# A change to a kernel

A Trainium2 kernel in Tile for eight cores. Each change is traced through the code before it is run; then its result is given, and at the end why.

## The inputs

From the reference program:

~~~python
kernel_name = 'mk_prb_d1_jaxref_r8_678f8f'
_drawn_inputs = setup_float32
def setup_float32(seed: int=0):
    np.random.seed(seed)
    _w = jnp.asarray
    def _L0_attn_setup():
        import jax, jax.numpy as jnp
        import numpy as np
        B, T, H = (4, 512, 256)
        G_EPS = 0.5
        LN_EPS = 1e-05
        INIT_STD = 0.02
        def _g_log(x):
            return jnp.where(x >= 0, jnp.log(jax.nn.relu(x) + G_EPS), -jax.nn.softplus(-x))
        key = jax.random.key(0)
        ks = jax.random.split(key, 4)
        return {'hidden_states': jax.random.normal(ks[0], (B, T, H), jnp.float32), 'W_z': jax.random.normal(ks[1], (H, H), jnp.float32) * INIT_STD, 'b_z': jnp.zeros((H,), jnp.float32), 'W_h': jax.random.normal(ks[2], (H, H), jnp.float32) * INIT_STD, 'b_h': jnp.zeros((H,), jnp.float32), 'ln_w': jnp.ones((H,), jnp.float32), 'ln_b': jnp.zeros((H,), jnp.float32), 'h0': jax.random.normal(ks[3], (H,), jnp.float32) * INIT_STD}
    _L0_attn_in = _L0_attn_setup()
    def _L0_ffn_setup():
        import jax, jax.numpy as jnp
        import numpy as np
        NUM_EXPERTS = 8
        TOP_K = 2
        HIDDEN = 256
        FFN = 704
        BATCH, SEQ = (2, 128)
        key = jax.random.key(0)
        ks = jax.random.split(key, 5)
        scale = 0.02
        hidden_states = jax.random.normal(ks[0], (BATCH, SEQ, HIDDEN), dtype=jnp.float32)
        w_gate = jax.random.normal(ks[1], (NUM_EXPERTS, HIDDEN), dtype=jnp.float32) * scale
        w1 = jax.random.normal(ks[2], (NUM_EXPERTS, FFN, HIDDEN), dtype=jnp.float32) * scale
        w2 = jax.random.normal(ks[3], (NUM_EXPERTS, HIDDEN, FFN), dtype=jnp.float32) * scale
        w3 = jax.random.normal(ks[4], (NUM_EXPERTS, FFN, HIDDEN), dtype=jnp.float32) * scale
        return {'hidden_states': hidden_states, 'w_gate': w_gate, 'w1': w1, 'w2': w2, 'w3': w3}
    _L0_ffn_in = _L0_ffn_setup()
    _d = {'L0_attn_hidden_states': _L0_attn_in['hidden_states'], 'L0_attn_W_z': _L0_attn_in['W_z'], 'L0_attn_b_z': _L0_attn_in['b_z'], 'L0_attn_W_h': _L0_attn_in['W_h'], 'L0_attn_b_h': _L0_attn_in['b_h'], 'L0_attn_ln_w': _L0_attn_in['ln_w'], 'L0_attn_ln_b': _L0_attn_in['ln_b'], 'L0_attn_h0': _L0_attn_in['h0'], 'L0_ffn_w_gate': _L0_ffn_in['w_gate'], 'L0_ffn_w1': _L0_ffn_in['w1'], 'L0_ffn_w2': _L0_ffn_in['w2'], 'L0_ffn_w3': _L0_ffn_in['w3']}
    _x0 = _d['L0_attn_hidden_states']
    _d['L0_attn_hidden_states'] = jax.random.normal(jax.random.fold_in(jax.random.key(0), 1), (2, 1024, 256), dtype=_x0.dtype)
    del _x0
    return _d
def setup_float32(seed=0):
    import zlib
    import numpy as np
    out = dict(_drawn_inputs(seed))
    spreads = {'L0_attn_b_z': (0.0, 1.18),
     'L0_attn_b_h': (0.0, 0.939),
     'L0_attn_ln_w': (1.0, 0.2),
     'L0_attn_ln_b': (0.0, 0.389)}
    factors = {'L0_attn_h0': 64.0,
     'L0_ffn_w_gate': 6.286,
     'L0_ffn_w1': 5.52,
     'L0_ffn_w2': 5.451,
     'L0_ffn_w3': 5.452,
     'L0_attn_W_h': 6.592}
    for name, (base, spread) in spreads.items():
        noise = np.random.default_rng([zlib.crc32(name.encode()), seed]).standard_normal(out[name].shape)
        drawn = base * np.exp(spread * noise) if base else spread * noise
        out[name] = jnp.asarray(drawn.astype(out[name].dtype))
    for name, factor in factors.items():
        out[name] = (out[name] * factor).astype(out[name].dtype)
    return out
def setup_inputs():
    return {k: jnp.asarray(v).astype(jnp.bfloat16) for k, v in setup_float32(0).items()}
~~~

## The kernel

This version passes the check below.

~~~python
import numpy as np
import concourse.bass as bass
from concourse import mybir
from contextlib import ExitStack
G = [list(range(8))]
C = 96
NTOT = 2 * 1025 * 256
BF = mybir.dt.bfloat16
F32 = mybir.dt.float32
U32 = mybir.dt.uint32
A = mybir.AluOpType
AF = mybir.ActivationFunctionType
AX = mybir.AxisListType
ET = mybir.EngineType
LNEXP = "natural_log_exp_and_others"
SILU = "silu_and_others"
def input_shard_spec():
    return {"L0_attn_hidden_states": (("core_a",), ("core_b", "hbm"), None)}
def kernel(tc, ins, outs):
    nc = tc.nc
    V, S, PE, GP, SY = nc.vector, nc.scalar, nc.tensor, nc.gpsimd, nc.sync
    x = ins["L0_attn_hidden_states"]
    out = outs[0]
    with ExitStack() as ctx:
        wk = ctx.enter_context(tc.sbuf_pool(name="wk", bufs=1))
        gp = ctx.enter_context(tc.sbuf_pool(name="gp", bufs=4))
        ps_l = ctx.enter_context(tc.psum_pool(name="ps_l", bufs=1))
        ps_b = ctx.enter_context(tc.psum_pool(name="ps_b", bufs=7))
        ctx.enter_context(tc.manual_schedule())
        def T(shape, dt, name):
            return wk.tile(shape, dt, name=name)
        def pb(shape, dt=F32):
            return ps_b.tile(shape, dt, name="pb")
        xt = T([128, 2, 256], BF, "xt")
        S.dma_start(out=xt[:], in_=x[0].rearrange("(n p) d -> p n d", p=128))
        S.preload_act_table_set(LNEXP)
        xT = T([128, 2, 256], BF, "xT")
        SY.dma_start_transpose(out=xT[:], in_=x[0])
        wg = T([128, 256], BF, "wg")
        brow = T([128, 2, 256], BF, "brow")
        epsc = T([128, 1], F32, "epsc")
        onesb = T([128, 256], BF, "onesb")
        V.memset(onesb[:], 1.0)
        V.memset(wg[:], 0.0)
        V.memset(brow[:], 0.0)
        V.memset(epsc[:], 1e-5)
        S.dma_start(out=wg[0:8, :], in_=ins["L0_ffn_w_gate"][:, :])
        wz = T([128, 2, 256], BF, "wz")
        wh = T([128, 2, 256], BF, "wh")
        S.dma_start(out=wz[:], in_=ins["L0_attn_W_z"][:, :].rearrange("(h p) d -> p h d", p=128))
        S.dma_start(out=wh[:], in_=ins["L0_attn_W_h"][:, :].rearrange("(h p) d -> p h d", p=128))
        SY.dma_start(out=brow[0:1, 0, :], in_=ins["L0_attn_b_z"][:].unsqueeze(0))
        SY.dma_start(out=brow[0:1, 1, :], in_=ins["L0_attn_b_h"][:].unsqueeze(0))
        pid = SY.partition_id()
        w1, w2, w3 = ins["L0_ffn_w1"], ins["L0_ffn_w2"], ins["L0_ffn_w3"]
        mine = lambda w: w[bass.ds(pid, 1), :, :].rearrange("a r c -> (a r) c")
        wa = T([128, 2, 2, 704], BF, "wa")
        wb = T([128, 6, 256], BF, "wb")
        SY.dma_start_transpose(out=wa[:, :, 0, :], in_=mine(w3))
        SY.dma_start_transpose(out=wa[:, :, 1, :], in_=mine(w1))
        SY.dma_start_transpose(out=wb[:, 0:5, :], in_=mine(w2)[:, 0:640])
        SY.dma_start_transpose(out=wb[:, 5:6, :], in_=mine(w2)[:, 576:704])
        h0 = T([128, 2], BF, "h0")
        SY.dma_start(out=h0[:], in_=ins["L0_attn_h0"][:].rearrange("(h p) -> p h", p=128))
        tab = np.full((8, 9), -1e30, np.float32)
        tab[:, 8] = 0.0
        for r in range(8):
            for q in range(8):
                if q // 4 == r // 4 and q < r:
                    tab[r, q] = 0.0
        table = nc.inline_tensor(tab, name="carry_mask")
        cmask = T([128, 9], F32, "cmask")
        SY.dma_start(out=cmask[:], in_=table[bass.ds(pid, 1), :].to_broadcast([128, 9]))
        lnw = T([128, 256], BF, "lnw")
        lnb = T([128, 256], BF, "lnb")
        SY.dma_start(out=lnw[:], in_=ins["L0_attn_ln_w"][:].unsqueeze(0).to_broadcast([128, 256]))
        SY.dma_start(out=lnb[:], in_=ins["L0_attn_ln_b"][:].unsqueeze(0).to_broadcast([128, 256]))
        onesf = T([128, 256], F32, "onesf")
        onesn = T([128, 128], F32, "onesn")
        ident = T([128, 128], BF, "ident")
        identf = T([128, 128], F32, "identf")
        trin = T([128, 256], F32, "trin")
        triSf = T([128, 128], F32, "triSf")
        triS = T([128, 128], BF, "triS")
        iot = T([128, C, 8], BF, "iot")
        iota8 = T([128, 8], F32, "iota8")
        GP.affine_select(out=ident[:], in_=onesb[:, 0:128], pattern=[[-1, 128]], compare_op=A.is_equal, fill=0.0, base=0, channel_multiplier=1)
        GP.affine_select(out=triS[:], in_=onesb[:, 0:128], pattern=[[1, 128]], compare_op=A.is_gt, fill=0.0, base=0, channel_multiplier=-1)
        GP.iota(out=iota8[:], pattern=[[1, 8]], base=0, channel_multiplier=0, allow_small_or_imprecise_dtypes=True)
        GP.iota(out=iot[:], pattern=[[1, C], [0, 8]], base=1, channel_multiplier=0, allow_small_or_imprecise_dtypes=True)
        GP.memset(onesf[:], 1.0)
        GP.affine_select(out=triSf[:], in_=onesf[:, 0:128], pattern=[[1, 128]], compare_op=A.is_gt, fill=0.0, base=0, channel_multiplier=-1)
        GP.memset(trin[:], -1.0)
        GP.affine_select(out=trin[:, 0:128], in_=trin[:, 0:128], pattern=[[1, 128]], compare_op=A.is_ge, fill=0.0, base=0, channel_multiplier=-1)
        GP.tensor_copy(identf[:], ident[:])
        GP.memset(onesn[:], 1.0 / NTOT)
        gt = T([128, 6, 8, C], BF, "gt")
        GP.memset(gt[0:64, 5, :, :], 0.0)
        def warm(k):
            p = pb([128, 256])
            for _ in range(k):
                PE.matmul(p[:], lhsT=onesb[:, 0:128], rhs=onesb[:], start=True, stop=True)
        warm(13)
        st = T([128, 2, 6], F32, "st")
        mv = T([128, 2, 2], F32, "mv")
        for n in range(2):
            V.bn_stats(out=st[:, n, :], in_=xt[:, n, :])
        for n in range(2):
            V.bn_aggr(out=mv[:, n, :], in_=st[:, n, :])
        rstd = T([128, 2], F32, "rstd")
        S.activation(rstd[:], mv[:, :, 1], AF.Ln, bias=epsc[:])
        S.activation(rstd[:], rstd[:], AF.Exp, scale=-0.5)
        pg_ = pb([128, 2, 128], BF)
        for dk in range(2):
            PE.transpose(pg_[:, dk, :], wg[:, dk * 128 : (dk + 1) * 128], ident[:])
        wgT = T([128, 2, 8], BF, "wgT")
        V.tensor_copy(wgT[:], pg_[:, :, 0:8])
        lg = pb([128, 3, 8])
        for dk in range(2):
            PE.matmul(lg[:, 2, :], lhsT=onesb[:, 0:128], rhs=wgT[:, dk, :], start=dk == 0, stop=dk == 1)
        for n in range(2):
            for dk in range(2):
                PE.matmul(lg[:, n, :], lhsT=xT[:, dk, n * 128 : (n + 1) * 128], rhs=wgT[:, dk, :], start=dk == 0, stop=dk == 1)
        gs = T([128, 8], F32, "gs")
        xn = T([128, 2, 256], BF, "xn")
        V.tensor_copy(gs[:], lg[:, 2, :])
        for n in range(2):
            V.tensor_scalar(out=xn[:, n, :], in0=xt[:, n, :], scalar1=mv[:, n, 0:1], scalar2=rstd[:, n : n + 1], op0=A.subtract, op1=A.mult)
        def transpose4(src, name):
            p = pb([128, 2, 256], BF)
            for h in range(2):
                for dk in range(2):
                    PE.transpose(p[:, dk, h * 128 : (h + 1) * 128], src[:, h, dk * 128 : (dk + 1) * 128], ident[:])
            t = T([128, 2, 256], BF, name)
            S.copy(t[:], p[:])
            return t
        wzT = transpose4(wz, "wzT")
        kz = pb([128, 2, 256])
        kh = pb([128, 2, 256])
        pxt = pb([128, 2, 256], BF)
        for n in range(2):
            for dk in range(2):
                PE.transpose(pxt[:, dk, n * 128 : (n + 1) * 128], xn[:, n, dk * 128 : (dk + 1) * 128], ident[:])
        xnT = T([128, 2, 256], BF, "xnT")
        S.copy(xnT[:], pxt[:])
        whT = transpose4(wh, "whT")
        lo_ = T([128, 2, 8], F32, "logits")
        t8 = T([128, 2, 8], F32, "t8")
        ix = T([128, 2, 8], U32, "ix")
        ixf = T([128, 2, 2], F32, "ixf")
        m0 = T([128, 2, 8], F32, "m0")
        m1 = T([128, 2, 8], F32, "m1")
        mask = T([128, 2, 8], BF, "mask")
        dl = T([128, 2, 8], F32, "dl")
        for n in range(2):
            V.scalar_tensor_tensor(out=lo_[:, n, :], in0=gs[:], scalar=mv[:, n, 0:1], in1=lg[:, n, :], op0=A.mult, op1=A.subtract, reverse1=True)
        for n in range(2):
            V.max(out=t8[:, n, :], in_=lo_[:, n, :])
        for n in range(2):
            V.max_index(out=ix[:, n, :], in_max=t8[:, n, :], in_values=lo_[:, n, :])
        V.tensor_copy(ixf[:], ix[:, :, 0:2])
        i8b = iota8[:].unsqueeze(1).to_broadcast([128, 2, 8])
        V.tensor_tensor(out=m0[:], in0=i8b, in1=ixf[:, :, 0:1].to_broadcast([128, 2, 8]), op=A.is_equal)
        V.tensor_tensor(out=m1[:], in0=i8b, in1=ixf[:, :, 1:2].to_broadcast([128, 2, 8]), op=A.is_equal)
        V.tensor_tensor(out=mask[:], in0=m0[:], in1=m1[:], op=A.add)
        def proj(k, wT, i):
            for h in range(2):
                for dk in range(2):
                    PE.matmul(k[:, h, :], lhsT=wT[:, dk, h * 128 : (h + 1) * 128], rhs=xnT[:, dk, :], start=h == 0 and dk == 0, stop=False, skip_group_check=True)
                PE.matmul(k[:, h, :], lhsT=brow[:, i, h * 128 : (h + 1) * 128], rhs=onesb[:], start=False, stop=True, skip_group_check=True)
        proj(kz, wzT, 0)
        pos = pb([128, 2, 8])
        PE.matmul(pos[:, 0, :], lhsT=triS[:], rhs=mask[:, 0, :], start=True, stop=True)
        PE.matmul(pos[:, 1, :], lhsT=onesb[:, 0:128], rhs=mask[:, 0, :], start=True, stop=False)
        PE.matmul(pos[:, 1, :], lhsT=triS[:], rhs=mask[:, 1, :], start=False, stop=True)
        pm = T([128, 2, 8], BF, "pm")
        V.scalar_tensor_tensor(out=pm[:], in0=pos[:], scalar=1.0, in1=mask[:], op0=A.add, op1=A.mult)
        proj(kh, whT, 1)
        kzf = kz[:].rearrange("p h t -> p (h t)")
        khf = kh[:].rearrange("p h t -> p (h t)")
        P = T([128, 2, C, 8], BF, "P")
        for n in range(2):
            V.tensor_tensor(out=P[:, n, :, :], in0=iot[:], in1=pm[:, n, :].unsqueeze(1).to_broadcast([128, C, 8]), op=A.is_equal)
        wr = T([128, 2, 128], BF, "wr")
        for wi in range(2):
            GP.tensor_copy(wr[:, :, wi * 64 : wi * 64 + 64], wa[:, :, wi, 640:704])
        l = T([128, 512], F32, "l")
        S.activation(l[:], kzf, AF.Abs)
        S.activation(l[:], l[:], AF.Exp, scale=-1.0)
        S.activation(l[:], l[:], AF.Ln, bias=1.0)
        xm = T([128, 512], F32, "xm")
        rl = T([128, 512], F32, "rl")
        l2 = T([128, 512], F32, "l2")
        gv = T([128, 512], F32, "gv")
        S.activation(xm[:], khf, AF.Relu, scale=-1.0)
        S.activation(rl[:], khf, AF.Relu)
        S.activation(rl[:], rl[:], AF.Ln, bias=1.0, scale=2.0)
        sp = T([128, 2, 256], F32, "sp")
        V.scalar_tensor_tensor(out=sp[:].rearrange("p h t -> p (h t)"), in0=kzf, scalar=0.0, in1=l[:], op0=A.max, op1=A.add)
        xg = T([128, 8, 2, C], BF, "xg")
        rx = T([128, 8, 2, C], BF, "rx")
        pgs = {}
        for n in range(2):
            for c in range(2):
                for dk in range(2):
                    if n == 0:
                        pgs[c, dk] = pb([128, C // 2, 8])
                    PE.matmul(pgs[c, dk][:], lhsT=xn[:, n, dk * 128 : (dk + 1) * 128], rhs=P[:, n, c * (C // 2) : (c + 1) * (C // 2), :], start=n == 0, stop=n == 1)
        PE.matmul(kz[:, 0, :], lhsT=triSf[:], rhs=sp[:, 0, :], start=False, stop=True, skip_group_check=True)
        PE.matmul(kz[:, 1, :], lhsT=onesf[:, 0:128], rhs=sp[:, 0, :], start=False, stop=False, skip_group_check=True)
        PE.matmul(kz[:, 1, :], lhsT=triSf[:], rhs=sp[:, 1, :], start=False, stop=True, skip_group_check=True)
        for c in range(2):
            for dk in range(2):
                o = xg[:, :, dk, c * (C // 2) : (c + 1) * (C // 2)].rearrange("p e s -> p s e")
                (S.copy if c == 1 and dk == 1 else V.tensor_copy)(o, pgs[c, dk][:])
        S.activation(l2[:], xm[:], AF.Exp, scale=-1.0)
        S.activation(l2[:], l2[:], AF.Ln, bias=1.0)
        with tc.collective(replica_groups=G, shared_outs=[rx[:]], sems=1) as cc:
            i = cc.remote_dma_broadcast_einops(rx[:], xg[:], remote_sem=cc.sems[0], rearrange="R p S k f -> S p R k f")
            cc.wait_inc(cc.sems[0], i, acquire=[rx[:]])
        GP.tensor_tensor(out=gv[:], in0=rl[:], in1=xm[:], op=A.subtract)
        for h in range(2):
            GP.tensor_tensor(out=gv[:, h * 256 : (h + 1) * 256], in0=gv[:, h * 256 : (h + 1) * 256], in1=l2[:, h * 256 : (h + 1) * 256], op=A.subtract)
        g0 = T([128, 4, 2], F32, "g0")
        V.tensor_scalar(out=g0[:, 0, :], in0=h0[:], scalar1=0.0, scalar2=None, op0=A.min)
        V.tensor_scalar(out=g0[:, 1, :], in0=h0[:], scalar1=0.0, scalar2=None, op0=A.max)
        for n in range(2):
            V.tensor_scalar(out=dl[:, n, :], in0=lo_[:, n, :], scalar1=t8[:, n, 0:1], scalar2=rstd[:, n : n + 1], op0=A.subtract, op1=A.mult)
        S.activation(g0[:, 2, :], g0[:, 0, :], AF.Exp)
        S.activation(g0[:, 2, :], g0[:, 2, :], AF.Ln, bias=1.0)
        S.activation(g0[:, 1, :], g0[:, 1, :], AF.Ln, bias=1.0, scale=2.0)
        ex = T([128, 2, 8], F32, "ex")
        S.activation(ex[:], dl[:], AF.Exp)
        exm = T([128, 2, 8], F32, "exm")
        den = T([128, 2], F32, "den")
        rden = T([128, 2], F32, "rden")
        wt = T([128, 2, 8], BF, "wt")
        u = T([128, 2, 256], F32, "u")
        M = T([128, 2, 257], F32, "M")
        V.memset(M[:, :, 0:1], -1e30)
        dd = T([128, 2, 2, 256], F32, "dd")
        Ss = T([128, 2, 256], F32, "Ss")
        ag = T([128, 9, 2, 2], F32, "ag")
        le = T([128, 2, 2], F32, "le")
        V.memset(ag[:, 8, :, 1], 1.0)
        for h in range(2):
            V.tensor_tensor(out=u[:, h, :], in0=gv[:, h * 256 : (h + 1) * 256], in1=kz[:, h, :], op=A.add)
            V.tensor_tensor_scan(out=M[:, h, 1:257], data0=u[:, h, :], data1=u[:, h, :], initial=-1e30, op0=A.max, op1=A.max)
            GP.tensor_tensor(out=dd[:, h, 0, :], in0=M[:, h, 0:256], in1=M[:, h, 1:257], op=A.subtract)
            V.tensor_tensor(out=dd[:, h, 1, :], in0=u[:, h, :], in1=M[:, h, 1:257], op=A.subtract)
        lhT = ps_l.tile([128, 2, 256], F32, name="lhT")
        for n in range(2):
            PE.matmul(lhT[:, n, :], lhsT=sp[:, 0, n * 128 : (n + 1) * 128], rhs=trin[:], start=n == 0, stop=False, skip_group_check=True)
            PE.matmul(lhT[:, n, 128:256], lhsT=sp[:, 1, n * 128 : (n + 1) * 128], rhs=trin[:, 0:128], start=False, stop=False, skip_group_check=True)
        ys = T([C, 8, 256], BF, "ys")
        HA, HB = slice(0, 5), slice(5, 8)
        def g1p(rs, j):
            ps = []
            nr = rs.stop - rs.start
            for p, wi in ((0, 1), (1, 0)):
                if j == 5 and p == 1:
                    break
                pp = pb([128, nr, C])
                for dk in range(2):
                    w = wa[:, dk, wi, j * 128 : (j + 1) * 128] if j < 5 else wr[:, dk, :]
                    PE.matmul(pp[:], lhsT=w, rhs=rx[:, rs, dk, :], start=dk == 0, stop=dk == 1)
                ps.append(pp)
            o = 64 if j == 5 else 0
            p1 = ps[0][o:128]
            p3 = ps[1][:] if j < 5 else ps[0][0:64]
            return p1, p3, o, nr, rs, j
        def g1v(p1, p3, o, nr, rs, j):
            s1 = gp.tile([128, nr, C], BF, name="s1")
            S.activation(s1[o:128], p1, AF.Silu)
            V.tensor_tensor(out=gt[o:128, j, rs, :], in0=s1[o:128], in1=p3, op=A.mult)
        def g2p(rs):
            py = pb([C, len(rs), 256])
            for q, r in enumerate(rs):
                for c in range(6):
                    PE.matmul(py[:, q, :], lhsT=gt[:, c, r, :], rhs=wb[:, c, :], start=c == 0, stop=c == 5)
            return py
        def g2v(py, rs, eng):
            eng(ys[:, rs[0] : rs[-1] + 1, :], py[:])
        for h in range(2):
            S.activation(dd[:, h, :, :], dd[:, h, :, :], AF.Exp)
        S.preload_act_table_set(SILU)
        for h in range(2):
            V.tensor_tensor_scan(out=Ss[:, h, :], data0=dd[:, h, 0, :], data1=dd[:, h, 1, :], initial=0.0, op0=A.mult, op1=A.add)
            if h == 0:
                V.tensor_copy(le[:, :, 0], M[:, :, 256])
        V.tensor_copy(le[:, :, 1], Ss[:, :, 255])
        GP.tensor_tensor(out=g0[:, 0, :], in0=g0[:, 0, :], in1=g0[:, 2, :], op=A.subtract)
        GP.tensor_tensor(out=g0[:, 0, :], in0=g0[:, 0, :], in1=g0[:, 1, :], op=A.add)
        GP.tensor_copy(ag[:, 8, :, 0], g0[:, 0, :])
        with tc.collective(replica_groups=G, shared_outs=[ag[:, 0:8]], sems=1) as cc:
            i = cc.remote_dma_broadcast_einops(ag[:, 0:8], le[:], remote_sem=cc.sems[0], repeat="R p h f -> S p R h f")
            cc.wait_inc(cc.sems[0], i, acquire=[ag[:, 0:8]])
        V.tensor_tensor(out=exm[:], in0=ex[:], in1=mask[:], op=A.mult)
        V.tensor_reduce(out=den[:], in_=exm[:], axis=AX.X, op=A.add)
        V.reciprocal(rden[:], den[:])
        V.tensor_tensor(out=wt[:], in0=exm[:], in1=rden[:].unsqueeze(2).to_broadcast([128, 2, 8]), op=A.mult)
        Pw = T([128, 2, C, 8], BF, "Pw")
        def weigh(n):
            GP.tensor_tensor(out=Pw[:, n, :, :], in0=P[:, n, :, :], in1=wt[:, n, :].unsqueeze(1).to_broadcast([128, C, 8]), op=A.mult)
        weigh(0)
        for j in range(6):
            g1v(*g1p(HA, j))
        S.preload_act_table_set(LNEXP)
        cM = T([128, 2, 9], F32, "cM")
        mc = T([128, 2], F32, "mc")
        Sc = T([128, 2], F32, "Sc")
        Mn = T([128, 2, 256], F32, "Mn")
        ea = T([128, 2, 256], F32, "ea")
        eb = T([128, 2, 256], F32, "eb")
        V.tensor_tensor(out=cM[:], in0=ag[:, :, :, 0].rearrange("p r h -> p h r"), in1=cmask[:].unsqueeze(1).to_broadcast([128, 2, 9]), op=A.add)
        V.tensor_reduce(out=mc[:], in_=cM[:], axis=AX.X, op=A.max)
        for h in range(2):
            V.tensor_scalar(out=Mn[:, h, :], in0=M[:, h, 1:257], scalar1=mc[:, h : h + 1], scalar2=None, op0=A.max)
            GP.tensor_tensor(out=ea[:, h, :], in0=M[:, h, 1:257], in1=Mn[:, h, :], op=A.subtract)
        V.tensor_tensor(out=cM[:], in0=cM[:], in1=mc[:].unsqueeze(2).to_broadcast([128, 2, 9]), op=A.subtract)
        weigh(1)
        S.activation(cM[:], cM[:], AF.Exp)
        S.activation(ea[:], ea[:], AF.Exp)
        for h in range(2):
            S.activation(eb[:, h, :], Mn[:, h, :], AF.Exp, scale=-1.0, bias=mc[:, h : h + 1])
        V.tensor_tensor(out=cM[:], in0=cM[:], in1=ag[:, :, :, 1].rearrange("p r h -> p h r"), op=A.mult)
        V.tensor_reduce(out=Sc[:], in_=cM[:], axis=AX.X, op=A.add)
        V.tensor_tensor(out=Ss[:], in0=Ss[:], in1=ea[:], op=A.mult)
        for h in range(2):
            V.scalar_tensor_tensor(out=Ss[:, h, :], in0=eb[:, h, :], scalar=Sc[:, h : h + 1], in1=Ss[:, h, :], op0=A.mult, op1=A.add)
        S.activation(Ss[:], Ss[:], AF.Ln)
        q0 = g2p((0, 1))
        for n in range(2):
            for h in range(2):
                PE.matmul(lhT[:, n, h * 128 : (h + 1) * 128], lhsT=Mn[:, h, n * 128 : (n + 1) * 128], rhs=identf[:], start=False, stop=False, skip_group_check=True)
        q1 = g2p((2, 3))
        q2 = g2p((4,))
        g2v(q0, (0, 1), V.tensor_copy)
        b0 = g1p(HB, 0)
        for n in range(2):
            for h in range(2):
                PE.matmul(lhT[:, n, h * 128 : (h + 1) * 128], lhsT=Ss[:, h, n * 128 : (n + 1) * 128], rhs=identf[:], start=False, stop=True, skip_group_check=True)
        sl = T([128, 2], F32, "sl")
        sg = T([128, 9, 2], F32, "sg")
        sq0 = T([128, 2], F32, "sq0")
        junk = T([128, 512], F32, "junk")
        lhf = lhT[:].rearrange("p n f -> p (n f)")
        S.activation(junk[:], lhf, AF.Square, accum_out=sl[:, 1:2])
        V.tensor_reduce(out=sg[:, 8, 0:1], in_=g0[:, 0, :], axis=AX.X, op=A.add)
        V.tensor_tensor(out=sq0[:], in0=g0[:, 0, :], in1=g0[:, 0, :], op=A.mult)
        V.tensor_reduce(out=sg[:, 8, 1:2], in_=sq0[:], axis=AX.X, op=A.add)
        V.tensor_scalar(out=sg[:, 8, :], in0=sg[:, 8, :], scalar1=2.0, scalar2=None, op0=A.mult)
        V.tensor_reduce(out=sl[:, 0:1], in_=lhf, axis=AX.X, op=A.add)
        with tc.collective(replica_groups=G, shared_outs=[sg[:, 0:8, :]], sems=1) as cc:
            i = cc.remote_dma_broadcast_einops(sg[:, 0:8, :], sl[:], remote_sem=cc.sems[0], repeat="R p f -> S p R f")
            cc.wait_inc(cc.sems[0], i, acquire=[sg[:, 0:8, :]])
        S.preload_act_table_set(SILU)
        xnf = T([128, 2, 256], F32, "xnf")
        pre = T([128, 2, 256], F32, "pre")
        for n in range(2):
            GP.tensor_scalar(out=xnf[:, n, :], in0=xt[:, n, :], scalar1=mv[:, n, 0:1], scalar2=rstd[:, n : n + 1], op0=A.subtract, op1=A.mult)
            GP.tensor_tensor(out=pre[:, n, :], in0=xt[:, n, :], in1=lnb[:], op=A.add)
        g2v(q1, (2, 3), V.tensor_copy)
        g2v(q2, (4,), V.tensor_copy)
        PT = T([C, 2, 8, 128], BF, "PT")
        for n in range(2):
            p = pb([C, 8, 128], BF)
            for e in range(8):
                PE.transpose(p[:, e, :], Pw[:, n, :, e], ident[:])
            V.tensor_copy(PT[:, n, :, :], p[:])
        g1v(*b0)
        for j in range(1, 6):
            g1v(*g1p(HB, j))
        S.preload_act_table_set(LNEXP)
        ss = T([128, 2], F32, "ss")
        V.tensor_reduce(out=ss[:], in_=sg[:].rearrange("p r f -> p f r"), axis=AX.X, op=A.add)
        pst = pb([128, 2])
        PE.matmul(pst[:], lhsT=onesn[:], rhs=ss[:], start=True, stop=True)
        q3 = g2p((5,))
        q4 = g2p((6, 7))
        ry = T([C, 8, 256], BF, "ry")
        mm = T([128, 2], F32, "mm")
        V.tensor_copy(mm[:], pst[:])
        vv = T([128, 2], F32, "vv")
        V.scalar_tensor_tensor(out=vv[:, 0:1], in0=mm[:, 0:1], scalar=mm[:, 0:1], in1=mm[:, 1:2], op0=A.mult, op1=A.subtract)
        S.activation(vv[:, 0:1], vv[:, 0:1], AF.Ln, scale=-float(NTOT) / (NTOT - 1))
        S.activation(vv[:, 0:1], vv[:, 0:1], AF.Exp, scale=-0.5)
        V.scalar_tensor_tensor(out=vv[:, 1:2], in0=mm[:, 0:1], scalar=-1.0, in1=vv[:, 0:1], op0=A.mult, op1=A.mult)
        hs = T([128, 2, 256], F32, "hs")
        st2 = T([128, 2, 6], F32, "st2")
        mv2 = T([128, 2, 2], F32, "mv2")
        rs2 = T([128, 2], F32, "rs2")
        for n in range(2):
            S.activation(hs[:, n, :], lhT[:, n, :], AF.Exp, bias=vv[:, 1:2], scale=vv[:, 0:1])
        g2v(q3, (5,), V.tensor_copy)
        S.copy(ys[:, 7, :], q4[:, 1, :])
        for n in range(2):
            V.tensor_tensor(out=hs[:, n, :], in0=hs[:, n, :], in1=xnf[:, n, :], op=A.add)
            if n == 0:
                V.tensor_copy(ys[:, 6, :], q4[:, 0, :])
            V.bn_stats(out=st2[:, n, :], in_=hs[:, n, :])
            V.bn_aggr(out=mv2[:, n, :], in_=st2[:, n, :])
        with tc.collective(replica_groups=G, shared_outs=[ry[:]], sems=1) as cc:
            i = cc.remote_dma_broadcast_einops(ry[:], ys[:], remote_sem=cc.sems[0], rearrange="R p S f -> S p R f")
            cc.wait_inc(cc.sems[0], i, acquire=[ry[:]])
        for n in range(2):
            S.activation(rs2[:, n : n + 1], mv2[:, n, 1:2], AF.Ln, bias=epsc[:])
            S.activation(rs2[:, n : n + 1], rs2[:, n : n + 1], AF.Exp, scale=-0.5)
        for n in range(2):
            V.scalar_tensor_tensor(out=hs[:, n, :], in0=hs[:, n, :], scalar=mv2[:, n, 0:1], in1=lnw[:], op0=A.subtract, op1=A.mult)
        for n in range(2):
            V.scalar_tensor_tensor(out=pre[:, n, :], in0=hs[:, n, :], scalar=rs2[:, n : n + 1], in1=pre[:, n, :], op0=A.mult, op1=A.add)
        ob = T([128, 2, 256], BF, "ob")
        ov = out[:, :, :].rearrange("b t d -> (b t) d").rearrange("(r n p) d -> p r n d", n=2, p=128)
        fin = [T([128, 8, 256], BF, f"fin{n}") for n in range(2)]
        with tc.collective(replica_groups=G, shared_outs=[f[:] for f in fin], sems=4) as cc:
            incs = []
            for n in range(2):
                pf = pb([128, 256])
                for e in range(8):
                    PE.matmul(pf[:], lhsT=PT[:, n, e, :], rhs=ry[:, e, :], start=e == 0, stop=e == 7)
                V.tensor_tensor(out=ob[:, n, :], in0=pre[:, n, :], in1=pf[:], op=A.add)
                for q in range(2):
                    w = slice(q * 64, q * 64 + 64)
                    incs.append(cc.remote_dma_broadcast_einops(fin[n][w], ob[w, n, :], remote_sem=cc.sems[2 * n + q], repeat="R p f -> S p R f"))
            for k in range(4):
                cc.wait_inc(cc.sems[k], incs[k], acquire=[fin[k // 2][(k % 2) * 64 : (k % 2) * 64 + 64]])
        for k in range(4):
            n, w = k // 2, slice((k % 2) * 64, (k % 2) * 64 + 64)
            (S if k % 2 else SY).dma_start(out=ov[w, :, n, :], in_=fin[n][w])
~~~

## The check

Each version is built for the chip and then run in the instruction-level simulator with its race detector on. The run must end, and the outputs must be finite and agree with the reference within bounds. A version can fail by a data race, a semaphore race, a deadlock, NaN or inf, wrong values, a read of memory that it has not written, or a refusal by the build. The simulator fills memory that was never written with NaN and refuses most reads of bytes that still belong to an earlier tile. Tile gives a tile its slot at its first write; tiles of one tag take their slots in the order in which the code first writes them, while other ready work may be reordered; a deadlock over slots is found when the kernel is built. The race detector takes semaphore waits and drains, with what follows from them, as order. Queue order serves between TensorE's matmuls and transposes, except in the row-tile case below; on another engine it does not order a compute instruction's write after an earlier compute instruction's read, whatever the distance. It also counts as data races, when nothing orders them, two engines on one PSUM bank and 32-partition quadrant, reads included; two matmuls from different row tiles of one tiling mode into one bank and quadrant; and two Pool instructions in which different Q7 cores both read or both write the same 16 partitions, the cores being counted from each operand's start partition. A wait on an engine's compute instruction covers its earlier compute instructions. Most reads of SBUF or PSUM bytes last written under another tensor's name are refused, padding included.

## Change 1, to the kernel above

~~~diff
--- before.py
+++ after.py
@@ -34,8 +34,16 @@
         xt = T([128, 2, 256], BF, "xt")
         S.dma_start(out=xt[:], in_=x[0].rearrange("(n p) d -> p n d", p=128))
         S.preload_act_table_set(LNEXP)
-        xT = T([128, 2, 256], BF, "xT")
-        SY.dma_start_transpose(out=xT[:], in_=x[0])
+        pid = SY.partition_id()
+        w1, w2, w3 = ins["L0_ffn_w1"], ins["L0_ffn_w2"], ins["L0_ffn_w3"]
+        mine = lambda w: w[bass.ds(pid, 1), :, :].rearrange("a r c -> (a r) c")
+        wa = T([128, 2, 2, 704], BF, "wa")
+        wb = T([128, 6, 256], BF, "wb")
+        SY.dma_start_transpose(out=wa[:, :, 0, :], in_=mine(w3))
+        SY.dma_start_transpose(out=wa[:, :, 1, :], in_=mine(w1))
+        SY.dma_start_transpose(out=wb[:, 0:5, :], in_=mine(w2)[:, 0:640])
+        w2r = T([128, 2, 64], BF, "w2r")
+        SY.dma_start(out=w2r[:], in_=mine(w2)[:, 640:704].rearrange("(h p) f -> p h f", p=128))
         wg = T([128, 256], BF, "wg")
         brow = T([128, 2, 256], BF, "brow")
         epsc = T([128, 1], F32, "epsc")
@@ -48,18 +56,9 @@
         wz = T([128, 2, 256], BF, "wz")
         wh = T([128, 2, 256], BF, "wh")
         S.dma_start(out=wz[:], in_=ins["L0_attn_W_z"][:, :].rearrange("(h p) d -> p h d", p=128))
+        S.dma_start(out=brow[0:1, 0, :], in_=ins["L0_attn_b_z"][:].unsqueeze(0))
         S.dma_start(out=wh[:], in_=ins["L0_attn_W_h"][:, :].rearrange("(h p) d -> p h d", p=128))
-        SY.dma_start(out=brow[0:1, 0, :], in_=ins["L0_attn_b_z"][:].unsqueeze(0))
-        SY.dma_start(out=brow[0:1, 1, :], in_=ins["L0_attn_b_h"][:].unsqueeze(0))
-        pid = SY.partition_id()
-        w1, w2, w3 = ins["L0_ffn_w1"], ins["L0_ffn_w2"], ins["L0_ffn_w3"]
-        mine = lambda w: w[bass.ds(pid, 1), :, :].rearrange("a r c -> (a r) c")
-        wa = T([128, 2, 2, 704], BF, "wa")
-        wb = T([128, 6, 256], BF, "wb")
-        SY.dma_start_transpose(out=wa[:, :, 0, :], in_=mine(w3))
-        SY.dma_start_transpose(out=wa[:, :, 1, :], in_=mine(w1))
-        SY.dma_start_transpose(out=wb[:, 0:5, :], in_=mine(w2)[:, 0:640])
-        SY.dma_start_transpose(out=wb[:, 5:6, :], in_=mine(w2)[:, 576:704])
+        S.dma_start(out=brow[0:1, 1, :], in_=ins["L0_attn_b_h"][:].unsqueeze(0))
         h0 = T([128, 2], BF, "h0")
         SY.dma_start(out=h0[:], in_=ins["L0_attn_h0"][:].rearrange("(h p) -> p h", p=128))
         tab = np.full((8, 9), -1e30, np.float32)
@@ -96,11 +95,14 @@
         GP.memset(onesn[:], 1.0 / NTOT)
         gt = T([128, 6, 8, C], BF, "gt")
         GP.memset(gt[0:64, 5, :, :], 0.0)
+        GP.memset(wb[0:64, 5, :], 0.0)
+        negid = T([128, 128], F32, "negid")
+        GP.tensor_scalar(out=negid[:], in0=identf[:], scalar1=-1.0, scalar2=None, op0=A.mult)
         def warm(k):
             p = pb([128, 256])
             for _ in range(k):
                 PE.matmul(p[:], lhsT=onesb[:, 0:128], rhs=onesb[:], start=True, stop=True)
-        warm(13)
+        warm(10)
         st = T([128, 2, 6], F32, "st")
         mv = T([128, 2, 2], F32, "mv")
         for n in range(2):
@@ -108,6 +110,12 @@
         for n in range(2):
             V.bn_aggr(out=mv[:, n, :], in_=st[:, n, :])
         rstd = T([128, 2], F32, "rstd")
+        pxT = pb([128, 2, 256], BF)
+        for n in range(2):
+            for dk in range(2):
+                PE.transpose(pxT[:, dk, n * 128 : (n + 1) * 128], xt[:, n, dk * 128 : (dk + 1) * 128], ident[:])
+        xT = T([128, 2, 256], BF, "xT")
+        S.copy(xT[:], pxT[:])
         S.activation(rstd[:], mv[:, :, 1], AF.Ln, bias=epsc[:])
         S.activation(rstd[:], rstd[:], AF.Exp, scale=-0.5)
         pg_ = pb([128, 2, 128], BF)
@@ -144,6 +152,10 @@
         xnT = T([128, 2, 256], BF, "xnT")
         S.copy(xnT[:], pxt[:])
         whT = transpose4(wh, "whT")
+        pw2 = pb([64, 256], BF)
+        for h in range(2):
+            PE.transpose(pw2[:, h * 128 : (h + 1) * 128], w2r[:, h, :], ident[:])
+        S.copy(wb[64:128, 5, :], pw2[:])
         lo_ = T([128, 2, 8], F32, "logits")
         t8 = T([128, 2, 8], F32, "t8")
         ix = T([128, 2, 8], U32, "ix")
@@ -163,6 +175,14 @@
         V.tensor_tensor(out=m0[:], in0=i8b, in1=ixf[:, :, 0:1].to_broadcast([128, 2, 8]), op=A.is_equal)
         V.tensor_tensor(out=m1[:], in0=i8b, in1=ixf[:, :, 1:2].to_broadcast([128, 2, 8]), op=A.is_equal)
         V.tensor_tensor(out=mask[:], in0=m0[:], in1=m1[:], op=A.add)
+        for n in range(2):
+            V.tensor_scalar(out=dl[:, n, :], in0=lo_[:, n, :], scalar1=t8[:, n, 0:1], scalar2=rstd[:, n : n + 1], op0=A.subtract, op1=A.mult)
+        ex = T([128, 2, 8], F32, "ex")
+        S.activation(ex[:], dl[:], AF.Exp)
+        exm = T([128, 2, 8], F32, "exm")
+        den = T([128, 2], F32, "den")
+        rden = T([128, 2], F32, "rden")
+        wt = T([128, 2, 8], BF, "wt")
         def proj(k, wT, i):
             for h in range(2):
                 for dk in range(2):
@@ -185,17 +205,18 @@
         for wi in range(2):
             GP.tensor_copy(wr[:, :, wi * 64 : wi * 64 + 64], wa[:, :, wi, 640:704])
         l = T([128, 512], F32, "l")
+        xm = T([128, 512], F32, "xm")
+        rl = T([128, 512], F32, "rl")
+        l2 = T([128, 512], F32, "l2")
+        sp = T([128, 2, 256], F32, "sp")
         S.activation(l[:], kzf, AF.Abs)
         S.activation(l[:], l[:], AF.Exp, scale=-1.0)
         S.activation(l[:], l[:], AF.Ln, bias=1.0)
-        xm = T([128, 512], F32, "xm")
-        rl = T([128, 512], F32, "rl")
-        l2 = T([128, 512], F32, "l2")
-        gv = T([128, 512], F32, "gv")
-        S.activation(xm[:], khf, AF.Relu, scale=-1.0)
+        V.tensor_scalar(out=xm[:], in0=khf, scalar1=0.0, scalar2=None, op0=A.min)
         S.activation(rl[:], khf, AF.Relu)
         S.activation(rl[:], rl[:], AF.Ln, bias=1.0, scale=2.0)
-        sp = T([128, 2, 256], F32, "sp")
+        S.activation(l2[:], xm[:], AF.Exp)
+        S.activation(l2[:], l2[:], AF.Ln, bias=1.0)
         V.scalar_tensor_tensor(out=sp[:].rearrange("p h t -> p (h t)"), in0=kzf, scalar=0.0, in1=l[:], op0=A.max, op1=A.add)
         xg = T([128, 8, 2, C], BF, "xg")
         rx = T([128, 8, 2, C], BF, "rx")
@@ -206,36 +227,45 @@
                     if n == 0:
                         pgs[c, dk] = pb([128, C // 2, 8])
                     PE.matmul(pgs[c, dk][:], lhsT=xn[:, n, dk * 128 : (dk + 1) * 128], rhs=P[:, n, c * (C // 2) : (c + 1) * (C // 2), :], start=n == 0, stop=n == 1)
-        PE.matmul(kz[:, 0, :], lhsT=triSf[:], rhs=sp[:, 0, :], start=False, stop=True, skip_group_check=True)
-        PE.matmul(kz[:, 1, :], lhsT=onesf[:, 0:128], rhs=sp[:, 0, :], start=False, stop=False, skip_group_check=True)
-        PE.matmul(kz[:, 1, :], lhsT=triSf[:], rhs=sp[:, 1, :], start=False, stop=True, skip_group_check=True)
+        def acc(w, src, h, o, last=False):
+            PE.matmul(kz[:, o, :], lhsT=w, rhs=src[:, h * 256 : (h + 1) * 256], start=False, stop=last, skip_group_check=True)
+        spf = sp[:].rearrange("p h t -> p (h t)")
+        acc(triSf[:], spf, 0, 0)
+        acc(identf[:], xm, 0, 0)
+        acc(identf[:], xm, 1, 1)
+        acc(onesf[:, 0:128], spf, 0, 1)
+        acc(triSf[:], spf, 1, 1)
+        for h in range(2):
+            acc(identf[:], rl, h, h)
+            acc(negid[:], l2, h, h, True)
         for c in range(2):
             for dk in range(2):
-                o = xg[:, :, dk, c * (C // 2) : (c + 1) * (C // 2)].rearrange("p e s -> p s e")
-                (S.copy if c == 1 and dk == 1 else V.tensor_copy)(o, pgs[c, dk][:])
-        S.activation(l2[:], xm[:], AF.Exp, scale=-1.0)
-        S.activation(l2[:], l2[:], AF.Ln, bias=1.0)
+                V.tensor_copy(xg[:, :, dk, c * (C // 2) : (c + 1) * (C // 2)].rearrange("p e s -> p s e"), pgs[c, dk][:])
+        V.tensor_tensor(out=exm[:], in0=ex[:], in1=mask[:], op=A.mult)
+        V.tensor_reduce(out=den[:], in_=exm[:], axis=AX.X, op=A.add)
+        V.reciprocal(rden[:], den[:])
+        V.tensor_tensor(out=wt[:], in0=exm[:], in1=rden[:].unsqueeze(2).to_broadcast([128, 2, 8]), op=A.mult)
+        Pw = T([128, 2, C, 8], BF, "Pw")
+        def weigh(n):
+            GP.tensor_tensor(out=Pw[:, n, :, :], in0=P[:, n, :, :], in1=wt[:, n, :].unsqueeze(1).to_broadcast([128, C, 8]), op=A.mult)
+        weigh(0)
+        V.tensor_tensor(out=Pw[:, 1, :, :], in0=P[:, 1, :, :], in1=wt[:, 1, :].unsqueeze(1).to_broadcast([128, C, 8]), op=A.mult)
         with tc.collective(replica_groups=G, shared_outs=[rx[:]], sems=1) as cc:
             i = cc.remote_dma_broadcast_einops(rx[:], xg[:], remote_sem=cc.sems[0], rearrange="R p S k f -> S p R k f")
             cc.wait_inc(cc.sems[0], i, acquire=[rx[:]])
-        GP.tensor_tensor(out=gv[:], in0=rl[:], in1=xm[:], op=A.subtract)
-        for h in range(2):
-            GP.tensor_tensor(out=gv[:, h * 256 : (h + 1) * 256], in0=gv[:, h * 256 : (h + 1) * 256], in1=l2[:, h * 256 : (h + 1) * 256], op=A.subtract)
         g0 = T([128, 4, 2], F32, "g0")
         V.tensor_scalar(out=g0[:, 0, :], in0=h0[:], scalar1=0.0, scalar2=None, op0=A.min)
         V.tensor_scalar(out=g0[:, 1, :], in0=h0[:], scalar1=0.0, scalar2=None, op0=A.max)
-        for n in range(2):
-            V.tensor_scalar(out=dl[:, n, :], in0=lo_[:, n, :], scalar1=t8[:, n, 0:1], scalar2=rstd[:, n : n + 1], op0=A.subtract, op1=A.mult)
         S.activation(g0[:, 2, :], g0[:, 0, :], AF.Exp)
         S.activation(g0[:, 2, :], g0[:, 2, :], AF.Ln, bias=1.0)
         S.activation(g0[:, 1, :], g0[:, 1, :], AF.Ln, bias=1.0, scale=2.0)
-        ex = T([128, 2, 8], F32, "ex")
-        S.activation(ex[:], dl[:], AF.Exp)
-        exm = T([128, 2, 8], F32, "exm")
-        den = T([128, 2], F32, "den")
-        rden = T([128, 2], F32, "rden")
-        wt = T([128, 2, 8], BF, "wt")
-        u = T([128, 2, 256], F32, "u")
+        PT = T([C, 2, 8, 128], BF, "PT")
+        def ptrans(n):
+            p = pb([C, 8, 128], BF)
+            for e in range(8):
+                PE.transpose(p[:, e, :], Pw[:, n, :, e], ident[:])
+            S.copy(PT[:, n, :, :], p[:])
+        ptrans(0)
         M = T([128, 2, 257], F32, "M")
         V.memset(M[:, :, 0:1], -1e30)
         dd = T([128, 2, 2, 256], F32, "dd")
@@ -244,16 +274,16 @@
         le = T([128, 2, 2], F32, "le")
         V.memset(ag[:, 8, :, 1], 1.0)
         for h in range(2):
-            V.tensor_tensor(out=u[:, h, :], in0=gv[:, h * 256 : (h + 1) * 256], in1=kz[:, h, :], op=A.add)
-            V.tensor_tensor_scan(out=M[:, h, 1:257], data0=u[:, h, :], data1=u[:, h, :], initial=-1e30, op0=A.max, op1=A.max)
+            V.tensor_tensor_scan(out=M[:, h, 1:257], data0=kz[:, h, :], data1=kz[:, h, :], initial=-1e30, op0=A.max, op1=A.max)
             GP.tensor_tensor(out=dd[:, h, 0, :], in0=M[:, h, 0:256], in1=M[:, h, 1:257], op=A.subtract)
-            V.tensor_tensor(out=dd[:, h, 1, :], in0=u[:, h, :], in1=M[:, h, 1:257], op=A.subtract)
+        for h in range(2):
+            V.tensor_tensor(out=dd[:, h, 1, :], in0=kz[:, h, :], in1=M[:, h, 1:257], op=A.subtract)
         lhT = ps_l.tile([128, 2, 256], F32, name="lhT")
         for n in range(2):
             PE.matmul(lhT[:, n, :], lhsT=sp[:, 0, n * 128 : (n + 1) * 128], rhs=trin[:], start=n == 0, stop=False, skip_group_check=True)
             PE.matmul(lhT[:, n, 128:256], lhsT=sp[:, 1, n * 128 : (n + 1) * 128], rhs=trin[:, 0:128], start=False, stop=False, skip_group_check=True)
         ys = T([C, 8, 256], BF, "ys")
-        HA, HB = slice(0, 5), slice(5, 8)
+        HA, HB = slice(0, 4), slice(4, 8)
         def g1p(rs, j):
             ps = []
             nr = rs.stop - rs.start
@@ -295,17 +325,8 @@
         with tc.collective(replica_groups=G, shared_outs=[ag[:, 0:8]], sems=1) as cc:
             i = cc.remote_dma_broadcast_einops(ag[:, 0:8], le[:], remote_sem=cc.sems[0], repeat="R p h f -> S p R h f")
             cc.wait_inc(cc.sems[0], i, acquire=[ag[:, 0:8]])
-        V.tensor_tensor(out=exm[:], in0=ex[:], in1=mask[:], op=A.mult)
-        V.tensor_reduce(out=den[:], in_=exm[:], axis=AX.X, op=A.add)
-        V.reciprocal(rden[:], den[:])
-        V.tensor_tensor(out=wt[:], in0=exm[:], in1=rden[:].unsqueeze(2).to_broadcast([128, 2, 8]), op=A.mult)
-        Pw = T([128, 2, C, 8], BF, "Pw")
-        def weigh(n):
-            GP.tensor_tensor(out=Pw[:, n, :, :], in0=P[:, n, :, :], in1=wt[:, n, :].unsqueeze(1).to_broadcast([128, C, 8]), op=A.mult)
-        weigh(0)
-        for j in range(6):
+        for j in range(3):
             g1v(*g1p(HA, j))
-        S.preload_act_table_set(LNEXP)
         cM = T([128, 2, 9], F32, "cM")
         mc = T([128, 2], F32, "mc")
         Sc = T([128, 2], F32, "Sc")
@@ -318,7 +339,13 @@
             V.tensor_scalar(out=Mn[:, h, :], in0=M[:, h, 1:257], scalar1=mc[:, h : h + 1], scalar2=None, op0=A.max)
             GP.tensor_tensor(out=ea[:, h, :], in0=M[:, h, 1:257], in1=Mn[:, h, :], op=A.subtract)
         V.tensor_tensor(out=cM[:], in0=cM[:], in1=mc[:].unsqueeze(2).to_broadcast([128, 2, 9]), op=A.subtract)
-        weigh(1)
+        for j in range(3, 6):
+            g1v(*g1p(HA, j))
+        S.preload_act_table_set(LNEXP)
+        sl = T([128, 2], F32, "sl")
+        sg = T([128, 9, 2], F32, "sg")
+        sq0 = T([128, 2], F32, "sq0")
+        sln = T([128, 3], F32, "sln")
         S.activation(cM[:], cM[:], AF.Exp)
         S.activation(ea[:], ea[:], AF.Exp)
         for h in range(2):
@@ -328,29 +355,29 @@
         V.tensor_tensor(out=Ss[:], in0=Ss[:], in1=ea[:], op=A.mult)
         for h in range(2):
             V.scalar_tensor_tensor(out=Ss[:, h, :], in0=eb[:, h, :], scalar=Sc[:, h : h + 1], in1=Ss[:, h, :], op0=A.mult, op1=A.add)
-        S.activation(Ss[:], Ss[:], AF.Ln)
         q0 = g2p((0, 1))
+        lhf = lhT[:].rearrange("p n f -> p (n f)")
         for n in range(2):
             for h in range(2):
                 PE.matmul(lhT[:, n, h * 128 : (h + 1) * 128], lhsT=Mn[:, h, n * 128 : (n + 1) * 128], rhs=identf[:], start=False, stop=False, skip_group_check=True)
-        q1 = g2p((2, 3))
-        q2 = g2p((4,))
-        g2v(q0, (0, 1), V.tensor_copy)
-        b0 = g1p(HB, 0)
-        for n in range(2):
-            for h in range(2):
-                PE.matmul(lhT[:, n, h * 128 : (h + 1) * 128], lhsT=Ss[:, h, n * 128 : (n + 1) * 128], rhs=identf[:], start=False, stop=True, skip_group_check=True)
-        sl = T([128, 2], F32, "sl")
-        sg = T([128, 9, 2], F32, "sg")
-        sq0 = T([128, 2], F32, "sq0")
-        junk = T([128, 512], F32, "junk")
-        lhf = lhT[:].rearrange("p n f -> p (n f)")
-        S.activation(junk[:], lhf, AF.Square, accum_out=sl[:, 1:2])
+        for h in range(2):
+            S.activation(Ss[:, h, :], Ss[:, h, :], AF.Ln, accum_out=sln[:, h : h + 1])
+        V.tensor_reduce(out=sln[:, 2:3], in_=lhf, axis=AX.X, op=A.add)
         V.tensor_reduce(out=sg[:, 8, 0:1], in_=g0[:, 0, :], axis=AX.X, op=A.add)
         V.tensor_tensor(out=sq0[:], in0=g0[:, 0, :], in1=g0[:, 0, :], op=A.mult)
         V.tensor_reduce(out=sg[:, 8, 1:2], in_=sq0[:], axis=AX.X, op=A.add)
         V.tensor_scalar(out=sg[:, 8, :], in0=sg[:, 8, :], scalar1=2.0, scalar2=None, op0=A.mult)
-        V.tensor_reduce(out=sl[:, 0:1], in_=lhf, axis=AX.X, op=A.add)
+        g2v(q0, (0, 1), V.tensor_copy)
+        q1 = g2p((2, 3))
+        g2v(q1, (2, 3), V.tensor_copy)
+        b0 = g1p(HB, 0)
+        b1 = g1p(HB, 1)
+        for h in range(2):
+            for n in range(2):
+                PE.matmul(lhT[:, n, h * 128 : (h + 1) * 128], lhsT=Ss[:, h, n * 128 : (n + 1) * 128], rhs=identf[:], start=False, stop=True, skip_group_check=True)
+        junk = T([128, 512], F32, "junk")
+        S.activation(junk[:], lhf, AF.Square, accum_out=sl[:, 1:2])
+        V.tensor_reduce(out=sl[:, 0:1], in_=sln[:], axis=AX.X, op=A.add)
         with tc.collective(replica_groups=G, shared_outs=[sg[:, 0:8, :]], sems=1) as cc:
             i = cc.remote_dma_broadcast_einops(sg[:, 0:8, :], sl[:], remote_sem=cc.sems[0], repeat="R p f -> S p R f")
             cc.wait_inc(cc.sems[0], i, acquire=[sg[:, 0:8, :]])
@@ -360,24 +387,18 @@
         for n in range(2):
             GP.tensor_scalar(out=xnf[:, n, :], in0=xt[:, n, :], scalar1=mv[:, n, 0:1], scalar2=rstd[:, n : n + 1], op0=A.subtract, op1=A.mult)
             GP.tensor_tensor(out=pre[:, n, :], in0=xt[:, n, :], in1=lnb[:], op=A.add)
-        g2v(q1, (2, 3), V.tensor_copy)
-        g2v(q2, (4,), V.tensor_copy)
-        PT = T([C, 2, 8, 128], BF, "PT")
-        for n in range(2):
-            p = pb([C, 8, 128], BF)
-            for e in range(8):
-                PE.transpose(p[:, e, :], Pw[:, n, :, e], ident[:])
-            V.tensor_copy(PT[:, n, :, :], p[:])
         g1v(*b0)
-        for j in range(1, 6):
+        g1v(*b1)
+        for j in range(2, 6):
             g1v(*g1p(HB, j))
         S.preload_act_table_set(LNEXP)
         ss = T([128, 2], F32, "ss")
         V.tensor_reduce(out=ss[:], in_=sg[:].rearrange("p r f -> p f r"), axis=AX.X, op=A.add)
         pst = pb([128, 2])
         PE.matmul(pst[:], lhsT=onesn[:], rhs=ss[:], start=True, stop=True)
-        q3 = g2p((5,))
-        q4 = g2p((6, 7))
+        q3 = g2p((4, 5))
+        q4 = g2p((6,))
+        q5 = g2p((7,))
         ry = T([C, 8, 256], BF, "ry")
         mm = T([128, 2], F32, "mm")
         V.tensor_copy(mm[:], pst[:])
@@ -392,12 +413,13 @@
         rs2 = T([128, 2], F32, "rs2")
         for n in range(2):
             S.activation(hs[:, n, :], lhT[:, n, :], AF.Exp, bias=vv[:, 1:2], scale=vv[:, 0:1])
-        g2v(q3, (5,), V.tensor_copy)
-        S.copy(ys[:, 7, :], q4[:, 1, :])
+        g2v(q3, (4, 5), V.tensor_copy)
+        g2v(q5, (7,), S.copy)
+        ptrans(1)
         for n in range(2):
             V.tensor_tensor(out=hs[:, n, :], in0=hs[:, n, :], in1=xnf[:, n, :], op=A.add)
             if n == 0:
-                V.tensor_copy(ys[:, 6, :], q4[:, 0, :])
+                g2v(q4, (6,), V.tensor_copy)
             V.bn_stats(out=st2[:, n, :], in_=hs[:, n, :])
             V.bn_aggr(out=mv2[:, n, :], in_=st2[:, n, :])
         with tc.collective(replica_groups=G, shared_outs=[ry[:]], sems=1) as cc:
~~~

### Trace

1. The diff, in order.
- SY queue: the xT DMA transpose goes. The w3, w1 and w2 transposes move up. `w2r` [128,2,64] is loaded for the tail of w2.
- The `brow` loads move to the S queue. GP zeroes `wb[0:64,5]` and builds `negid`. `warm` drops to 10.
- `pxT` (tag pb) and an S copy make `xT`. `pw2` (pb, [64,256] BF) fills `wb[64:128,5]`.
- `dl` and `ex` move up. `xm` changes sign and moves to V. `l2` moves up.
- `kz` receives `xm`, `rl` and `-l2` through matmuls. `gv` and `u` go.
- Weights and `Pw` move up, with half on V. `ptrans(0)` moves early and `ptrans(1)` late.
- The scan and `dd` read `kz` directly. The halves become 4+4. The sums use `sln`. The g2p groups are regrouped.

2. Tail of w2. `w2r[p,h,f]` is w2[h*128+p, 640+f]. Each transpose takes [128,64] to [64,128], so `pw2[f, h*128+p]` is right. `S.copy(wb[64:128, 5, :], pw2[:])` puts f on partition 64+f, where `gt[64:128,5]` holds f. Partitions 0..63 of chunk 5 are written by the GP memsets of both `wb` and `gt`. All of chunk 5 is written before `g2p`.

3. xT. The old DMA gave x transposed as [d, dk, t]. The new transposes write `pxT[:, dk, n*128:...]` from `xt[:, n, dk*128:...]`, the same layout, in bf16 at 1024 bytes. `ident` and `xt` have writers earlier, and `lg` reads `xT` after the S copy.

4. Algebra. The old u was kz + rl - relu(-kh) - l2. The new xm is min(kh,0), which is -relu(-kh), and l2 is ln(1+exp(xm)), the same value. The acc calls add xm by `identf`, rl by `identf` and l2 by `negid`. For o=0 they are tri·sp0, xm0, rl0, -l2. For o=1 they are xm1, ones·sp0, tri·sp1, rl1, -l2. The slice `src[:, h*256:...]` is legal on the flat [128,512] tiles. All have start=False after the one start=True in proj, whose later writes set the bits of both halves. The sums match.

5. Can the `kz` bank be written while ACT or V still reads it? Abs and the sp op read kz. The first acc matmul depends on sp, which depends on l, and the others are queued behind it on TensorE, so both reads are ordered before them. `kh` is read by V (xm) and by S (rl). Tile serialises a same-bank pair of two engines within a tensor.

6. Operands of the new scan: `V.tensor_tensor_scan(out=M[:, h, 1:257], data0=kz[:, h, :], data1=kz[:, h, :], ...)`. Before, both were `u` in SBUF. Now both tensor inputs are in PSUM. The Trainium skill's PSUM page states that a VectorE instruction may take at most one tensor input from PSUM, and that given two the chip reads the second as zeros without an error. The listed exceptions are pointer scalars and the MATCH_VALUE_LOAD pairs, and a scan is neither. The surrounding code keeps the rule: `gs` is copied out of `lg` before it is combined with `lg`, and `dd[:, h, 1, :]` pairs kz with M in SBUF.

7. What would zeros do if nothing refused it? The state becomes max(state, u, 0). M is only a stabiliser. dd uses differences to the same M, the carry sends that M with its S, and the result M + ln S is independent of the clamp. The cumulative sp runs over hidden units, so u is mostly large and positive, and a clamp at 0 costs little range. Wrong values therefore do not follow. What remains is whether the build enforces the operand rule, and no printed line shows the builder's check.

8. pb slots, seven. At the pgs tiles: kz plus four, with kh already read by earlier instructions. `ptrans(0)`: kz plus one. After `q0` and `q1` are copied, `b0` and `b1` hold four. At the tail: pst, q3, q4, q5 and ptrans(1) make five. Every accessor needed for a release precedes the pressing write, so no slot cycle forms. Sizes: [128,4,96] F32 is 1536 bytes, and [96,8,128] BF is 2048 bytes, one bank.

9. Early weights. `dl` was declared earlier and reads `lo_`, `t8` and `rstd`, all written. `mask` precedes `exm`. `Pw[:,0]` comes from GP and `Pw[:,1]` from V, both before their transposes. `weigh(1)` is removed, and the V line replaces it. `ptrans(0)` waits on GP's weigh, which waits only on V's earlier `wt`, so there is no cycle.

10. Sums. `sln[:,2]` is taken from lhT after the Mn matmuls and before the Ss ones. `sln[:,0:2]` sums ln Ss over time per hidden partition. `onesn` later sums over all partitions, so the total equals the old one. The read of lhT falls inside an open group. The PSUM page allows a synchronised read of a partial sum, and Tile orders V between the two sets of PE writes. Square runs after the last matmul.

11. Halves and groups. HA covers 0..3, read by q0 (0,1) and q1 (2,3). HB covers 4..7, read by (4,5), (6) and (7). All eight rows of `ys` are written before the broadcast. Between the SILU preload and LNEXP, ACT runs only Silu, and no Ln or Exp slips in. Space: `gv` and `u` free 4096 bytes per partition, against roughly 800 added.

12. Weighing. Dataflow, slots, groups and values hold in every traced place. The single breach is the scan with two PSUM tensor inputs, present on every schedule. If a build check covers it, the kernel is refused before running. If not, the max form hides the zeros and the version would pass. The forecast is a refusal by the build, with real doubt because that check is unseen.

Verdict before the run: the build refuses it (chance of passing: 45 in 100).

### Result

The version was refused by the build.

~~~text
AssertionError: tensor_tensor_scan: data0 and data1 cannot both be in PSUM
~~~

## Trying a fix

Step 6 found this fault: `data0=kz[:, h, :]` and `data1=kz[:, h, :]` are the two PSUM inputs that the `tensor_tensor_scan` message rejects. Since both ops are max, one input can be an SBUF floor of -1e30, which keeps the direct read of `kz`. No other printed line repeats it.

~~~diff
--- before.py
+++ after.py
@@ -269,4 +269,6 @@
         M = T([128, 2, 257], F32, "M")
         V.memset(M[:, :, 0:1], -1e30)
+        floor = T([128, 256], F32, "floor")
+        V.memset(floor[:], -1e30)
         dd = T([128, 2, 2, 256], F32, "dd")
         Ss = T([128, 2, 256], F32, "Ss")
@@ -275,5 +277,5 @@
         V.memset(ag[:, 8, :, 1], 1.0)
         for h in range(2):
-            V.tensor_tensor_scan(out=M[:, h, 1:257], data0=kz[:, h, :], data1=kz[:, h, :], initial=-1e30, op0=A.max, op1=A.max)
+            V.tensor_tensor_scan(out=M[:, h, 1:257], data0=kz[:, h, :], data1=floor[:], initial=-1e30, op0=A.max, op1=A.max)
             GP.tensor_tensor(out=dd[:, h, 0, :], in0=M[:, h, 0:256], in1=M[:, h, 1:257], op=A.subtract)
         for h in range(2):
~~~

The scan now has one PSUM input, and max(kz, state, -1e30) is the running maximum the change wanted. `floor` is written once on V and costs 1024 bytes per partition, less than `gv` and `u` gave back. PSUM slots do not change. The refusal may have hidden a later fault; the least certain place is the read of `lhf` between two sets of matmuls. A pass is likely. Chance of passing: 80 in 100.

The patched version passed the check.

The pass confirms that one tensor input of the scan in SBUF satisfies the build, and that a floor of -1e30 keeps the outputs within bounds; the patched version was not run on a chip. The patch cures the fault. It gives up 1024 bytes per partition and one V memset, and no part of the change. The read of `lhf` that the forecast doubted passed as written. The three lines (the tile, its memset and the scan operand) were tested together.

## Why change 1 failed

The deciding rule is the build's own, and the Trainium skill's PSUM page states the same limit: at most one PSUM tensor input for a VectorE instruction. Naming the same bytes twice does not help. Before the change, `u` held the sum in SBUF and fed both scan inputs, while the add before it paired `gv` in SBUF with the bank.

On a chip. The build refuses this version, so no program exists and nothing reaches a chip.

The trace in hindsight. Step 6 decided it: it found both scan inputs in PSUM, saw that `u` had been in SBUF, and ruled out the listed exceptions.

The recounts hold. `gv` and `u` free 2048 bytes each, 4096 together. `w2r` (256), `negid` (512) and `sln` (12) add 780, near the stated 800. `b0` and `b1` hold four slots, and the tail holds five of seven.

Steps 7 and 12 left open whether the builder enforces the rule, since no printed line showed its check; the assertion settles that. The patched version keeps all the rest of the change, so its pass also agrees with the trace on slots, `sln`, `wb` and the `kz` sums. Step 7's account of an unrefused build is not run.

To carry over. When a change drops an SBUF intermediate and lets a VectorE instruction read the matmul bank directly, list the memory of every tensor input of that instruction. Two tensor inputs in PSUM break the rule even when both are the same slice; pointer scalars and the inputs of the MATCH_VALUE_LOAD pairs do not count.
